# A change to a kernel

A Trainium2 kernel in raw Bass. Each change is traced through the code before it is run; then its result is given, and at the end why.

## The inputs

The reference program's inputs, by name, type and shape:

~~~text
x: float32 [32, 128, 128]
ctx_1024: float32 [32, 128, 128]
mask_BxS2_bf1: bool [32, 128]
g_xattn: float32 [2]
g_ffn: float32 [2]
L0_xattn_wq: float32 [128, 128]
L0_xattn_bq: float32 [128]
L0_xattn_wk: float32 [128, 128]
L0_xattn_bk: float32 [128]
L0_xattn_wv: float32 [128, 128]
L0_xattn_bv: float32 [128]
L0_xattn_wo: float32 [128, 128]
L0_xattn_bo: float32 [128]
L0_ffn_gate_w: float32 [128, 8]
L0_ffn_gate_b: float32 [8]
L0_ffn_w1: float32 [8, 128, 512]
L0_ffn_b1: float32 [8, 512]
L0_ffn_w2: float32 [8, 512, 128]
L0_ffn_b2: float32 [8, 128]
L1_xattn_Wq: float32 [128, 128]
L1_xattn_bq: float32 [128]
L1_xattn_Wk: float32 [128, 128]
L1_xattn_bk: float32 [128]
L1_xattn_Wv: float32 [128, 128]
L1_xattn_bv: float32 [128]
L1_xattn_Wo: float32 [128, 128]
L1_xattn_bo: float32 [128]
L1_ffn_W1: float32 [8, 128, 512]
L1_ffn_b1: float32 [8, 512]
L1_ffn_W2: float32 [8, 512, 128]
L1_ffn_b2: float32 [8, 128]
L1_ffn_Wr: float32 [128, 8]
L1_ffn_br: float32 [8]
~~~

## The kernel

This version passes the check below. Parts that the changes do not touch are left out, as marked.

~~~python
import numpy as np
from contextlib import ExitStack
import concourse.bass as bass
from concourse import mybir
from concourse.alu_op_type import AluOpType as ALU
class Tile:
    def __init__(self, layer, lap, v):
        self.layer, self.lap, self.v = layer, lap, v
    def at(self, k):
        v = self.v + k
        return Tile(self.layer, self.lap + v // 4, v % 4)
    @property
    def i(self):
        return self.lap * 4 + self.v
    @property
    def u(self):
        return self.v % 2
    def count(self, n_tiles):
        return self.lap * 4 + (self.v + n_tiles * self.layer)
    def laps2(self, n_tiles):
        return self.lap * 2 + (self.v // 2 + self.layer * len(range(self.u, n_tiles, 2)))
    def laps4(self, n_tiles):
        return self.lap + self.layer * len(range(self.v, n_tiles, 4))
class Group:
    def __init__(self, layer, turn, ring):
        self.layer, self.turn, self.ring = layer, turn, ring
    def at(self, k):
        r = self.ring + k
        return Group(self.layer, self.turn + r // 3, r % 3)
    @property
    def g(self):
        return self.turn * 3 + self.ring
    def count(self, n_groups):
        return self.turn * 3 + (self.ring + n_groups * self.layer)
    def laps(self, n_groups):
        return self.turn + self.layer * len(range(self.ring, n_groups, 3))
def wait(eng, sem, value):
    if isinstance(value, int) and value <= 0:
        return
    eng.wait_ge(sem, value)
def alone(eng, sem, value):
    wait(eng, sem, value)
    if not isinstance(value, int):
        eng.nop(nofuse=True)
def flamingo_kernel(nc, x, ctx_1024, mask_BxS2_bf1, g_xattn, g_ffn,
# ... lines 46 to 51 left out
    ACT = mybir.ActivationFunctionType
    AX = mybir.AxisListType.X
    NB, S, DM = x.shape
    H, DK = 16, 8
    GB = 2
    NG = NB // GB
    W = GB * S
    NP = H // 2
    PRODUCTS = [(0, 0), (0, 1), (0, 2), (1, 0), (1, 1), (2, 0)]
    NPR = len(PRODUCTS)
    RUNS = [(0, 3), (3, 2), (5, 1)]
    RP = 2 * NPR * DK
    RS = RP + 3
    RT = RS + 6
    E, F = L0_ffn_w1.shape[0], L0_ffn_w1.shape[2]
    FC = F // 128
    T = 128
    NT = NB * S // T + E - 1
    EPS = 1e-5
    SCALE = float(np.float32(1.0) / np.sqrt(np.float32(DK)))
    FILL = 1e8
# ... lines 73 to 76 left out
    with stack:
        def sb(name, shape, dt=f32):
            return stack.enter_context(nc.sbuf_tensor(name, shape, dt))
        def sem(name):
            return stack.enter_context(nc.semaphore(name))
        def row(ap):
            return ap.rearrange("(a n) -> a n", a=1)
# ... lines 84 to 99 left out
        mask8 = sb("mask8", [NB, S], u8)
        mval = sb("mval", [NB, S])
        mparts = sb("mparts", [NB, 3, S], bf16)
        mres = sb("mres", [NB, S])
        B1, B2, W2 = F, F + FC, F + FC + DM
        EW = W2 + FC * DM
        ex = sb("ex", [128, E, EW])
# ... lines 107 to 133 left out
        XR = 4
# ... lines 135 to 142 left out
        Qst = [sb(f"Qst{j}", [128, NP, 2, GB, S], bf16) for j in range(3)]
        Kst = [sb(f"Kst{j}", [128, NP, GB, S], bf16) for j in range(3)]
        Vm = [sb(f"Vm{j}", [128, GB, 4, 128]) for j in range(3)]
# ... lines 146 to 153 left out
        P = sb("P", [128, 4, 512])
# ... lines 155 to 158 left out
        R = sb("R", [128, GB, 128])
# ... lines 160 to 166 left out
        SB = [stack.enter_context(nc.psum_tensor(f"SB{i}", [128, 512], f32)) for i in range(2)]
        ST = [stack.enter_context(nc.psum_tensor(f"ST{i}", [128, 512], f32)) for i in range(2)]
        PV = [stack.enter_context(nc.psum_tensor(f"PV{i}", [128, 512], f32)) for i in range(2)]
        M = [stack.enter_context(nc.psum_tensor(f"M{i}", [128, 512], f32)) for i in range(2)]
        q_dram = nc.dram_tensor("q_parts", [3, 3, 2 * DK, NP * 2 * W], bf16, kind="Internal").ap()
        k_dram = nc.dram_tensor("k_parts", [3, 3, 2 * DK, NP * W], bf16, kind="Internal").ap()
        m_dram = nc.dram_tensor("mask_parts", [3, NB * S], bf16, kind="Internal").ap()
        xn2_dram = nc.dram_tensor("tokens_normed", [NB * S, DM], f32, kind="Internal").ap()
        y_dram = nc.dram_tensor("expert_outputs", [NB * S + NT * T, DM], f32, kind="Internal").ap()
        s_ex, s_b1l, s_b1t, s_b1s = (sem(n) for n in ("experts_loaded", "b1_loaded", "b1_transposed", "b1_stored"))
        s_ri, s_rt = sem("route_constants"), sem("route_steps")
# ... lines 178 to 180 left out
        s_sg = sem("stage_filled")
# ... lines 182 to 186 left out
        s_w, s_x, s_b, s_mk = sem("w_loaded"), sem("x_loaded"), sem("small_loaded"), sem("mask_loaded")
        s_c = [sem(f"ctx_loaded{j}") for j in range(3)]
        s_bk = sem("bias_columns_loaded")
        s_id, s_cst, s_set = sem("ident_steps"), sem("constants_ready"), sem("setup_steps")
        s_tg, s_wtp, s_wte, s_wo_s = sem("tanh_ready"), sem("w_transposed"), sem("w_stored"), sem("out_w_scaled")
        s_mst, s_mpw = sem("mask_steps"), sem("mask_parts_written")
# ... lines 193 to 204 left out
        s_ns, s_mTp, s_mTe = sem("max_split"), sem("max_transposed"), sem("max_stored")
        s_md = [sem(f"max_rows_loaded{b}") for b in range(GB)]
        s_st, s_exp, s_pv = sem("shifted_scores_done"), sem("exp_done"), sem("pv_done")
        s_rec, s_nrm, s_wo, s_xa = sem("recip_done"), sem("ctx_normed"), sem("out_proj_done"), sem("x_added")
        s_xb = sem("out_bias_added")
        s_st2, s_pw2, s_xn2 = sem("norm2_stats"), sem("norm2_rstd"), sem("xn2_ready")
        s_q0, s_dz, s_bT, s_bp, s_bc = (sem(n) for n in ("q_rows_zero", "dram_zeroed", "bias_transposed", "bias_permuted", "bias_columns"))
        s_qz, s_kz = sem("q_stacks_zero"), sem("k_stacks_set")
        s_x2k = sem("xn2_kept")
        s_x2T, s_x2Te, s_lg, s_lga = sem("xn2T_done"), sem("xn2T_stored"), sem("logits_done"), sem("logits_stored")
        s_out = sem("out_written")
        expert_ins = [(L0_ffn_w1, L0_ffn_b1, L0_ffn_w2, L0_ffn_b2), (L1_ffn_W1, L1_ffn_b1, L1_ffn_W2, L1_ffn_b2)]
        NXD = 8
        def span(gr_):
            return bass.ds(gr_.g * GB, GB) if not isinstance(gr_.g, int) else slice(gr_.g * GB, gr_.g * GB + GB)
        def tokens(gr_):
            n = GB * S
            return bass.ds(gr_.g * n, n) if not isinstance(gr_.g, int) else slice(gr_.g * n, gr_.g * n + n)
        def one(index):
            return bass.ds(index, 1) if not isinstance(index, int) else slice(index, index + 1)
        def cols(gr_):
            return bass.ds(gr_.g * W, W) if not isinstance(gr_.g, int) else slice(gr_.g * W, gr_.g * W + W)
        def turns(layer, step):
            def parts(g):
                return {"A0": -5 <= g <= NG - 6, "A1": -4 <= g <= NG - 5, "A2": -3 <= g <= NG - 4,
                        "A3": -2 <= g <= NG - 3, "B": -1 <= g <= NG - 2, "C": 0 <= g <= NG - 1, "D": 1 <= g <= NG, "D2": 2 <= g <= NG + 1}
            first, rounds = 2, (NG - 5) // 3
            for g in range(-5, first):
                step(Group(layer, g // 3, g % 3), **parts(g))
            yield rounds, lambda i: [step(Group(layer, i + (first + u) // 3, (first + u) % 3), **parts(first))
                                     for u in range(3)]
            for g in range(first + 3 * rounds, NG + 2):
                step(Group(layer, g // 3, g % 3), **parts(g))
        def experts(eng, L, step):
            for i in range(-2, 2):
                step(Tile(L, i // 4, i % 4), T2=True, F1=i >= -1, F2=i >= 0)
            rounds = (NT - 4) // 4
            with eng.Fori(0, rounds) as h:
                for u in range(2, 6):
                    step(Tile(L, h + u // 4, u % 4), T2=True, F1=True, F2=True)
            for i in range(2 + 4 * rounds, NT):
                step(Tile(L, i // 4, i % 4), T2=i + 2 < NT, F1=i + 1 < NT, F2=True)
        def attention(eng, layer, step):
            for n, body in turns(layer, step):
                with eng.Fori(0, n) as i:
                    body(i)
        block = stack.enter_context(nc.Block())
        @block.sync
        def _(sp):
            for L in range(2):
                for n in range(4):
                    sp.dma_start(wnat[:, 4 * L + n, :], wqkvo[L][n]).then_inc(s_w, 16)
            for n in range(NXD):
                k = NB // NXD
                sp.dma_start(x_sb[:, n * k:(n + 1) * k, :], x[n * k:(n + 1) * k].rearrange("b s d -> s b d")).then_inc(s_x, 16)
            sp.dma_start(maskrep[:, :], mask_BxS2_bf1.rearrange("b s -> (b s)").partition_broadcast(128)).then_inc(s_mk, 16)
            sp.dma_start(mask8[:, :], mask_BxS2_bf1).then_inc(s_mk, 16)
            def expert_loads(L):
                w1, b1, w2, b2 = expert_ins[L]
                sp.dma_start(ex[:, :, 0:F], w1.rearrange("e p n -> p e n")).then_inc(s_ex, 16)
                for c in range(FC):
                    sp.dma_start(ex[:, :, W2 + c * DM:W2 + (c + 1) * DM],
                                 w2[:, c * 128:(c + 1) * 128, :].rearrange("e p n -> p e n")).then_inc(s_ex, 16)
                sp.dma_start(ex[:, :, B2:W2], b2.partition_broadcast(128)).then_inc(s_ex, 16)
            for L in range(2):
                sp.dma_start(b1n[:, L, :], expert_ins[L][1].rearrange("e (c p) -> (e c) p", p=128)).then_inc(s_b1l, 16)
            expert_loads(0)
            sp.wait_ge(s_qz, 1)
            for j in range(3):
                sp.dma_start(q_dram[j].rearrange("t r n -> (t r) n"), Qst[0][0:6 * DK].rearrange("r p s b q -> r (p s b q)")
                             ).then_inc(s_dz, 16)
            sp.wait_ge(s_mst, 5)
            sp.dma_start(m_dram.rearrange("r (b k) -> b r k", b=NB), mparts[:, :, :]).then_inc(s_mpw, 16)
            def max_rows(gr_, b):
                alone(sp, s_mTe, gr_.count(NG) * GB + b + 1)
                for s in range(2):
                    sp.dma_start(Qst[gr_.ring][RS + 3 * s:RS + 3 * s + 3, :, s, b, :],
                                 mT[24 * s:24 * s + 24, b, :]).then_inc(s_md[b], 16)
            def rows_load(gr_, N):
                alone(sp, s_xu, (N - 2) * GB)
                sp.dma_start(yg[gr_.ring][:, :, :], y_dram[tokens(gr_)].rearrange("(b s) d -> s b d", s=S)
                             ).then_inc(s_yg[gr_.ring], 16)
            def step(c, A0, A1, A2, A3, B, C, D, D2):
# ... lines 288 to 290 left out
                if A3:
# ... lines 292 to 303 left out
                    if l.layer == 1:
                        src = m_dram[:, cols(l)].rearrange("r (o n) -> r o n", o=1).to_broadcast([3, NP, W])
                        sp.dma_start(Kst[j][RP:RS].rearrange("r p b k -> r p (b k)"), src).then_inc(s_kr[j], 16)
                if A1:
                    alone(sp, s_cTp, a1.count(NG) - 2)
                    sp.dma_start(cg[a1.ring][:, :, :], ctx_1024[span(a1)].rearrange("b s d -> s b d")).then_inc(s_c[a1.ring], 16)
                if A2:
                    j, N = a.ring, a.count(NG)
                    if isinstance(a.g, int) and a.g == 0:
                        sp.wait_ge(s_cst, 12)
                        sp.wait_ge(s_kz, 6)
                        sp.wait_ge(s_mpw, 16)
                        sp.wait_ge(s_dz, 48)
                    alone(sp, s_s, (N - 3) * 8 + 8)
                    alone(sp, s_qs, N + 1)
                    for s in range(2):
                        sp.dma_start(q_dram[j][:, s * DK:(s + 1) * DK, :].rearrange("t d (p s n) -> s (d p) t n", p=NP, s=2)[s],
                                     qp[64 * s:64 * s + 64, :, :]).then_inc(s_qw[j], 16)
                if B:
                    max_rows(s1, 0)
                if A2:
                    alone(sp, s_ks, N + 1)
                    sp.dma_start(k_dram[j].rearrange("t r (p n) -> (r p) t n", p=NP), kp[:, :, :]).then_inc(s_kw[j], 16)
                if D:
                    alone(sp, s_xn2, d.count(NG) + 1)
                    sp.dma_start(xn2_dram[tokens(d)].rearrange("(b s) d -> s b d", s=S), xn2g[:, :, :]).then_inc(s_x2k, 16)
                if A0 and a0.layer == 1:
                    rows_load(a0, a0.g)
            for L in range(2):
                if L == 1:
                    for u in range(2):
                        sp.wait_ge(s_ysw[u], len(range(u, NT, 2)) * 16)
                attention(sp, L, step)
                if L == 0:
                    sp.wait_ge(s_sg, NT)
                    expert_loads(1)
            for u in range(2):
                sp.wait_ge(s_ysw[u], 2 * len(range(u, NT, 2)) * 16)
            for g in range(NG):
                rows_load(Group(2, g // 3, g % 3), NG + g)
            sp.wait_ge(s_out, NG * 16)
        def k_loads(gr_):
            plain, masked = len(RUNS) * 16, (len(RUNS) + 1) * 16
            if gr_.layer == 0:
                return (gr_.turn + 1) * plain
            return len(range(gr_.ring, NG, 3)) * plain + (gr_.turn + 1) * masked
        @block.gpsimd
        def _(pool):
            pool.memset(ident[:, :], 0.0).then_inc(s_id, 1)
            pool.memset(ones_m[:, :, :], 0.0).then_inc(s_id, 1)
            pool.memset(half[:, :], -0.5).then_inc(s_cst, 1)
            pool.wait_ge(s_id, 2)
            pool.affine_select(out=ident[:, :], in_=ident[:, :], compare_op=ALU.not_equal, fill=1.0, base=0,
                               pattern=[[-1, 128]], channel_multiplier=1).then_inc(s_id, 1)
            for j in range(3):
                if j == 0:
                    pool.memset(Qst[j][:, :, :, :, :], 0.0).then_inc(s_qz, 1)
                pool.memset(Vm[j][:, :, :, :], 0.0).then_inc(s_cst, 1)
            for k in range(4):
                pool.memset(ones_m[:, k, 8 * k:8 * k + 8], 1.0).then_inc(s_cst, 1)
            pool.wait_ge(s_id, 3)
            pool.tensor_copy(identb[:, :], ident[:, :]).then_inc(s_cst, 1)
            def split(src, res, parts, steps, base, done):
                pool.tensor_copy(parts(0), src).then_inc(steps, 1)
                pool.wait_ge(steps, base + 1)
                pool.tensor_tensor(res, src, parts(0), ALU.subtract).then_inc(steps, 1)
                alone(pool, steps, base + 2)
                pool.tensor_copy(parts(1), res).then_inc(steps, 1)
                pool.wait_ge(steps, base + 3)
                pool.tensor_tensor(parts(2), res, parts(1), ALU.subtract).then_inc(done, 1)
            def rests(src, res, parts, rounded, rest, done, N):
                pool.wait_ge(rounded, 2 * N + 1)
                pool.tensor_tensor(res, src, parts[:, 0, :], ALU.subtract).then_inc(rest, 1)
                pool.wait_ge(rounded, 2 * N + 2)
                pool.tensor_tensor(parts[:, 2, :], res, parts[:, 1, :], ALU.subtract).then_inc(done, 1)
            def max_split(gr_, b):
                n = gr_.count(NG) * GB + b
                pool.wait_ge(s_max, gr_.count(NG) * 8 + 4 * b + 4)
                alone(pool, s_mTp, n - 1)
                split(negm[:, b, :, :], nres[:, b, :, :], lambda t: negp[:, b, :, t, :], s_ni, n * 3, s_ns)
            def rstd(stats, mv, ve, rs, s_stat, s_v, s_pw, N):
                alone(pool, s_stat, N + 1)
                pool.tensor_scalar_add(ve[:, :], mv[:, :, 1], EPS).then_inc(s_v, 1)
                pool.wait_ge(s_v, N + 1)
                pool.tensor_tensor(rs[:, :], ve[:, :], half[:, :], ALU.pow).then_inc(s_pw, 1)
            def step(c, A0, A1, A2, A3, B, C, D, D2):
# ... lines 390 to 392 left out
                if A3:
                    pool.wait_ge(s_xn, l.count(NG) + 1)
                    pool.tensor_tensor(x_sb[:, span(l), :], x_sb[:, span(l), :],
                                       bor[:, l.layer:l.layer + 1, :].to_broadcast([128, GB, DM]), ALU.add).then_inc(s_xb, 1)
                if A1:
                    rstd(st1, mv1, ve1, rs1, s_ag1, s_v1, s_pw1, a1.count(NG))
                if A2:
                    N = a.count(NG)
# ... lines 401 to 405 left out
                if A2:
                    rests(Kf[:, :], kres[:, :], kp, s_ki, s_kt, s_ks, N)
            pool.iota(e_int[:, :, :], pattern=[[0, NB], [1, E]], base=0, channel_multiplier=0).then_inc(s_ri, 1)
            pool.iota(t_int[:, :, :], pattern=[[1, NT], [0, E]], base=0, channel_multiplier=0).then_inc(s_ri, 1)
            pool.memset(tri[:, :], 1.0).then_inc(s_ri, 1)
            pool.wait_ge(s_ri, 3)
            pool.affine_select(out=tri[:, :], in_=tri[:, :], compare_op=ALU.is_gt, fill=0.0, base=0,
                               pattern=[[1, 128]], channel_multiplier=-1).then_inc(s_ri, 1)
            pool.memset(ones[:, :], 1.0).then_inc(s_ri, 1)
            pool.iota(count_i[:, :], pattern=[[1, 128]], base=0, channel_multiplier=0).then_inc(s_ri, 1)
            pool.iota(q1_i[:, :], pattern=[[0, 1]], base=1, channel_multiplier=1).then_inc(s_ri, 1)
            pool.iota(spare_i[:, :], pattern=[[T, NT]], base=NB * S + 1, channel_multiplier=1).then_inc(s_ri, 1)
            pool.wait_ge(s_wo_s, 5)
            def read_tile(t):
                alone(pool, s_ixr, t.count(NT) + 1)
                pool.indirect_dma_start(
                    out=xs[t.v][:, :], out_offset=None, in_=xn2_dram[:, :],
                    in_offset=bass.IndirectOffsetOnAxis(ap=ixr[t.v][:, :], axis=0)).then_inc(s_xl[t.v], 16)
            def slot_step(t, T2, F1, F2):
                if isinstance(t.i, int) and t.i == -2:
                    for k in range(2, 4):
                        read_tile(t.at(k))
                if not isinstance(t.i, int) or t.i + 4 < NT:
                    read_tile(t.at(4))
                if F2:
                    alone(pool, s_ixw, t.count(NT) + 1)
                    alone(pool, s_fy, t.count(NT) + 1)
                    pool.indirect_dma_start(
                        out=y_dram[:, :], out_offset=bass.IndirectOffsetOnAxis(ap=ixw[t.u][:, :], axis=0),
                        in_=ys[t.u][:, :], in_offset=None).then_inc(s_ysw[t.u], 16)
# ... lines 436 to 440 left out
        def _(act):
            for L in range(2):
                for n in (0, 1):
                    act.dma_start(bnat[2 * L + n:2 * L + n + 1, :], row(bqkvo[L][n])).then_inc(s_bk, 16)
                act.dma_start(bvr[:, L, :], bqkvo[L][2].partition_broadcast(128)).then_inc(s_b, 16)
                act.dma_start(bor[:, L, :], bqkvo[L][3].partition_broadcast(128)).then_inc(s_b, 16)
                act.dma_start(gw[:, L, :], gates[L][0]).then_inc(s_b, 16)
                act.dma_start(gb[:, L, :], gates[L][1].partition_broadcast(128)).then_inc(s_b, 16)
            act.dma_start(gr[:, 0:2], g_xattn.partition_broadcast(128)).then_inc(s_b, 16)
            act.dma_start(gr[:, 2:4], g_ffn.partition_broadcast(128)).then_inc(s_b, 16)
            act.wait_ge(s_b, 10 * 16)
            act.activation(tg[:, :], gr[:, :], ACT.Tanh).then_inc(s_tg, 1)
            def first_part(gr_, src, parts, ready, written, each, rounded):
                N = gr_.count(NG)
                act.wait_ge(ready, N + 1)
                if not (isinstance(N, int) and N == 0):
                    before = Group(0, (NG - 1) // 3, (NG - 1) % 3) if isinstance(gr_.g, int) and gr_.g == 0 else gr_.at(-1)
                    act.wait_ge(written[before.ring], (before.laps(NG) + 1) * each)
                act.activation(parts[:, 0, :], src[:, :], ACT.Copy).then_inc(rounded, 1)
            def second_part(gr_, res, parts, rest, rounded):
                act.wait_ge(rest, gr_.count(NG) + 1)
                act.activation(parts[:, 1, :], res[:, :], ACT.Copy).then_inc(rounded, 1)
            def keep_max(gr_, b):
                n = gr_.count(NG) * GB + b
                act.wait_ge(s_mTp, n + 1)
                wait(act, s_md[b], (gr_.count(NG)) * 32)
                act.activation(mT[:, b, :], M[b][0:48, 0:64].bitcast(bf16), ACT.Copy).then_inc(s_mTe, 1)
            def step(c, A0, A1, A2, A3, B, C, D, D2):
                s, a, d = c.at(1), c.at(3), c.at(-1)
                for n in range(8):
# ... lines 471 to 533 left out
            for g in range(NG):
                act.wait_ge(s_xu, (NG + g + 1) * GB)
                act.dma_start(out[g * GB:g * GB + GB].rearrange("b s d -> s b d"),
                              x_sb[:, g * GB:g * GB + GB, :]).then_inc(s_out, 16)
        @block.vector
        def _(dve):
            for j in range(3):
                dve.memset(Kst[j][96:128, :, :, :], 1.0).then_inc(s_kz, 1)
                dve.wait_ge(s_kz, 2 * j + 1)
                dve.memset(Kst[j][96:96 + 3, :, :, :], 0.0).then_inc(s_kz, 1)
                if j == 0:
                    dve.wait_ge(s_qz, 1)
                else:
                    dve.memset(Qst[j][96:128, :, :, :, :], 0.0).then_inc(s_q0, 1)
                    dve.wait_ge(s_q0, j)
                dve.memset(Qst[j][96:96 + 3, :, :, :, :], 1.0).then_inc(s_cst, 1)
            for L in range(2):
                for n in range(4):
                    m = 4 * L + n
                    dve.wait_ge(s_wtp, m + 1)
                    src = M[m % 2][:, 0:128]
                    if n < 2:
# ... lines 556 to 564 left out
            for s in range(2):
                last = dve.tensor_copy(bperm[:, :].rearrange("p (s d k e) -> p s d k e", s=2, d=DK, k=4)[:, s],
                                       bnat[:, :].rearrange("p (e s k d) -> p s d k e", s=2, d=DK, k=4)[:, s])
            last.then_inc(s_bp, 1)
            dve.wait_ge(s_bT, 1)
            dve.tensor_copy(bcol[:, :], M[0][:, 0:4]).then_inc(s_bc, 1)
            dve.wait_ge(s_bc, 1)
            for L in range(2):
                dve.tensor_scalar(wT[:, 4 * L + 3, :], wT[:, 4 * L + 3, :], tg[:, L:L + 1], None, ALU.mult).then_inc(s_wo_s, 1)
                dve.tensor_scalar(bor[:, L, :], bor[:, L, :], tg[:, L:L + 1], None, ALU.mult).then_inc(s_wo_s, 1)
            dve.tensor_scalar(bcol[:, :].rearrange("p (l n) -> p l n", n=2)[:, :, 0],
                              bcol[:, :].rearrange("p (l n) -> p l n", n=2)[:, :, 0], SCALE, None, ALU.mult).then_inc(s_wo_s, 1)
            dve.wait_ge(s_mk, 32)
            dve.tensor_scalar(mval[:, :], mask8[:, :], FILL, -FILL, ALU.mult, ALU.add).then_inc(s_mst, 1)
            dve.wait_ge(s_mst, 1)
            dve.tensor_copy(mparts[:, 0, :], mval[:, :]).then_inc(s_mst, 1)
            dve.wait_ge(s_mst, 2)
            dve.tensor_tensor(mres[:, :], mval[:, :], mparts[:, 0, :], ALU.subtract).then_inc(s_mst, 1)
            dve.wait_ge(s_mst, 3)
            dve.tensor_copy(mparts[:, 1, :], mres[:, :]).then_inc(s_mst, 1)
            dve.wait_ge(s_mst, 4)
            dve.tensor_tensor(mparts[:, 2, :], mres[:, :], mparts[:, 1, :], ALU.subtract).then_inc(s_mst, 1)
            def norm(gr_, b):
                n = gr_.count(NG) * GB + b
                dve.wait_ge(s_pv, gr_.count(NG) * 8 + 4 * b + 4)
                dve.reciprocal(R[:, b, :], PV[b][:, 128:256]).then_inc(s_rec, 1)
                dve.wait_ge(s_rec, n + 1)
                wait(dve, s_wo, n - 1)
                dve.tensor_tensor(cT[:, b, :], PV[b][:, 0:128], R[:, b, :], ALU.mult).then_inc(s_nrm, 1)
            def x_add(gr_, b):
                n = gr_.count(NG) * GB + b
                dve.wait_ge(s_wo, n + 1)
                dve.wait_ge(s_xb, gr_.count(NG) + 1)
                at = one(gr_.g * GB + b)
                dve.tensor_tensor(x_sb[:, at, :], x_sb[:, at, :],
                                  PV[b][:, 256:384].rearrange("p (o n) -> p o n", o=1), ALU.add).then_inc(s_xa, 1)
            def x_update(gr_, layer, N, j):
                dve.wait_ge(s_yg[j], (gr_.turn + 1 + (layer - 1) * len(range(j, NG, 3))) * 16)
                for b in range(GB):
                    at = one(gr_.g * GB + b)
                    dve.scalar_tensor_tensor(x_sb[:, at, :], yg[j][:, b:b + 1, :], gate[:, at], x_sb[:, at, :],
                                             ALU.mult, ALU.add).then_inc(s_xu, 1)
            def stats(gr_, st, mv, s_stat, s_agg, s_used, N):
                alone(dve, s_used, N)
                for b in range(GB):
                    dve.bn_stats(st[:, b, :], x_sb[:, one(gr_.g * GB + b), :].rearrange("p o n -> p (o n)")).then_inc(s_stat, 1)
                for b in range(GB):
                    alone(dve, s_stat, N * GB + b + 1)
                    last = dve.bn_aggr(mv[:, b, :], st[:, b, :])
                last.then_inc(s_agg, 1)
            def normed(gr_, mv, rs, to, done):
                for b in range(GB):
                    last = dve.tensor_scalar(to(b), x_sb[:, one(gr_.g * GB + b), :], mv[:, b, 0:1], rs[:, b:b + 1],
                                             ALU.subtract, ALU.mult)
                last.then_inc(done, 1)
            def step(c, A0, A1, A2, A3, B, C, D, D2):
                s, l, a, d, e, a1 = c.at(1), c.at(2), c.at(3), c.at(-1), c.at(-2), c.at(4)
                for n in range(8):
# ... lines 623 to 631 left out
                    if n == 0:
                        if D2:
                            dve.wait_ge(s_lg, e.count(NG) + 1)
                            dve.tensor_tensor(logits[:, span(e), :], M[1][:, 0:GB * E].rearrange("p (b e) -> p b e", e=E),
                                              gb[:, e.layer:e.layer + 1, :].to_broadcast([128, GB, E]), ALU.add).then_inc(s_lga, 1)
                        if D:
                            x_add(d, 0)
                    if n == 1 and D:
                        norm(d, 1)
                    if n == 2:
                        if A1:
                            if a1.layer == 0:
                                dve.wait_ge(s_x, 16 * NXD)
                            else:
                                x_update(a1, 1, a1.g, a1.ring)
                                alone(dve, s_xu, (a1.g + 1) * GB)
                            stats(a1, st1, mv1, s_st1, s_ag1, s_xn, a1.count(NG))
                    if n == 3 and A1:
                        dve.wait_ge(s_pw1, a1.count(NG) + 1)
                        wait(dve, s_xT, a1.count(NG))
                        normed(a1, mv1, rs1, lambda b: xn[:, b:b + 1, :], s_xn)
                    if n == 4 and D:
                        x_add(d, 1)
                    if n == 3 and A2 and a.layer == 1:
                        dve.wait_ge(s_k, a.count(NG) + 1)
                        wait(dve, s_ks, a.count(NG))
                        dve.scalar_tensor_tensor(Kf[:, :], M[0][:, 0:W], bcol[:, 3:4], maskrep[:, cols(a)],
                                                 ALU.add, ALU.mult).then_inc(s_kf, 1)
                    if n == 4:
                        if A3:
# ... lines 662 to 670 left out
                    if n == 4:
                        if D:
                            alone(dve, s_xa, (d.count(NG) + 1) * GB)
                            stats(d, st2, mv2, s_st2, s_ag2, s_xn2, d.count(NG))
                    if n == 5 and C:
                        norm(c, 0)
                    if n == 5:
                        if D:
                            dve.wait_ge(s_pw2, d.count(NG) + 1)
                            wait(dve, s_x2T, d.count(NG))
                            wait(dve, s_x2k, d.count(NG) * 16)
                            normed(d, mv2, rs2, lambda b: xn2g[:, b:b + 1, :], s_xn2)
            def route(L):
                R0 = L * 16
                n = [R0]
                def then(ins):
                    n[0] += 1
                    ins.then_inc(s_rt, 1)
                    dve.wait_ge(s_rt, n[0])
                dve.wait_ge(s_b1s, L + 1)
                if L == 1:
                    dve.wait_ge(s_sg, NT)
                dve.tensor_copy(ex[:, :, B1:B2], b1T[:, L, :].rearrange("p (e c) -> p e c", c=FC)).then_inc(s_b1s, 1)
                dve.wait_ge(s_lga, NG * (L + 1))
                every = lambda a: a.rearrange("p (b o) -> p b o", o=1).to_broadcast([128, NB, E])
# ... lines 696 to 706 left out
                then(dve.tensor_reduce(cnt[:, :], tot[:, :, :], AX, ALU.add))
                dve.tensor_scalar(cnt_i[:, 0, :], cnt[:, :], float(T - 1), None, ALU.add).then_inc(s_set, 1)
                dve.wait_ge(s_set, L * 5 + 1)
                dve.tensor_scalar(cnt_i[:, 1, :], cnt_i[:, 0, :], T.bit_length() - 1, None, ALU.arith_shift_right).then_inc(s_set, 1)
                dve.wait_ge(s_set, L * 5 + 2)
                dve.tensor_copy(tiles[:, :], cnt_i[:, 1, :]).then_inc(s_set, 1)
                dve.wait_ge(s_set, L * 5 + 3)
                dve.tensor_tensor_scan(cumt[:, :], ones[:, 0:E], tiles[:, :], 0.0, ALU.mult, ALU.add).then_inc(s_set, 1)
                dve.tensor_tensor_scan(cumn[:, :], ones[:, 0:E], cnt[:, :], 0.0, ALU.mult, ALU.add).then_inc(s_set, 1)
                dve.wait_ge(s_set, L * 5 + 5)
                then(dve.tensor_tensor(off[:, :], cumt[:, :], tiles[:, :], ALU.subtract))
# ... lines 718 to 725 left out
                assert n[0] == R0 + 16
                dve.tensor_reduce(slot_f[:, :], pos[:, :, :].rearrange("p e b -> p b e"), AX, ALU.add).then_inc(s_sl, 1)
                dve.tensor_tensor(past[:, :, :], t_row[:, :, :],
                                  cumt[0:1, :].rearrange("p (o e) -> p o e", o=1).to_broadcast([1, NT, E]), ALU.is_ge).then_inc(s_sl, 1)
                dve.wait_ge(s_sl, L * 4 + 2)
                dve.tensor_copy(slot_i[:, :], slot_f[:, :]).then_inc(s_sl, 1)
                dve.tensor_reduce(texp_f[:, :], past[:, :, :], AX, ALU.add).then_inc(s_sl, 1)
                dve.wait_ge(s_sl, L * 4 + 4)
                if L == 1:
                    dve.wait_ge(s_sg, NT)
                dve.tensor_scalar(texp[:, :], texp_f[:, :], float(E - 1), None, ALU.min).then_inc(s_slot, 1)
                I0 = L * 9
                dve.tensor_scalar(within_i[:, :], slot_i[:, :], T - 1, None, ALU.bitwise_and).then_inc(s_inv, 1)
# ... lines 739 to 744 left out
                counting = lambda n: count_f[:, 0:n].rearrange("p (o n) -> p o n", o=1).to_broadcast([128, NB, n])
                dve.tensor_tensor(at_tile[:, :, :], counting(NT), spread(tile[:, :], NT), ALU.is_equal).then_inc(s_oh, 1)
                dve.wait_ge(s_slot, L + 1)
                dve.wait_ge(s_oh, L * 4 + 1)
                dve.tensor_tensor(token_parts[:, :, 0, :], at_tile[:, :, :], spread(count_f[:, 0:NB], NT), ALU.mult).then_inc(s_oh, 1)
                dve.tensor_tensor(at_slot[:, :, :], counting(T), spread(within[:, :], T), ALU.is_equal).then_inc(s_oh, 1)
                dve.wait_ge(s_id1, L + 1)
                dve.tensor_copy(row1[:, :], M[0][:, NT:2 * NT]).then_inc(s_inv, 1)
                dve.wait_ge(s_inv, I0 + 5)
                dve.scalar_tensor_tensor(id1[:, :], M[0][:, 0:NT], float(S), row1[:, :], ALU.mult, ALU.add).then_inc(s_inv, 1)
                dve.wait_ge(s_inv, I0 + 6)
                dve.tensor_scalar(idx[:, :, 0], id1[:, :], 1.0, -1.0, ALU.max, ALU.add).then_inc(s_inv, 1)
                dve.tensor_scalar(empty[:, :], id1[:, :], 0.0, None, ALU.is_equal).then_inc(s_inv, 1)
                dve.wait_ge(s_inv, I0 + 8)
                dve.tensor_tensor(empty[:, :], empty[:, :], spare[:, :], ALU.mult).then_inc(s_inv, 1)
                dve.wait_ge(s_inv, I0 + 9)
                dve.scalar_tensor_tensor(idx[:, :, 1], id1[:, :], -1.0, empty[:, :], ALU.add, ALU.add).then_inc(s_tok, 1)
                dve.wait_ge(s_tok, L + 1)
                dve.wait_ge(s_rx, L + 1)
                dve.tensor_reduce(gsum[:, :], expd[:, :, :], AX, ALU.add).then_inc(s_gt, 1)
                dve.wait_ge(s_gt, L * 3 + 1)
                dve.reciprocal(gate[:, :], gsum[:, :]).then_inc(s_gt, 1)
                dve.wait_ge(s_gt, L * 3 + 2)
                dve.tensor_scalar(gate[:, :], gate[:, :], tg[:, 2 + L:3 + L], None, ALU.mult).then_inc(s_gt, 1)
                dve.wait_ge(s_gt, L * 3 + 3)
            def read_index(t):
                wait(dve, s_ft, t.count(NT) - 3)
                dve.tensor_copy(ixr[t.v][:, :], idx[:, one(t.i), 0]).then_inc(s_ixr, 1)
            def slot_step(t, T2, F1, F2):
# ... lines 774 to 778 left out
                if T2:
                    t2 = t.at(2)
                    e = dve.value_load(texp[0:1, one(t2.i)], min_val=0, max_val=E - 1)
                    wait(dve, s_fy, t2.count(NT) - 3)
                    dve.tensor_copy(stg[t2.v][:, :], ex[:, bass.ds(e, 1), :].rearrange("p o n -> p (o n)")).then_inc(s_sg, 1)
                if F2:
                    n = t.count(NT)
                    dve.wait_ge(s_f2, n + 1)
                    wait(dve, s_ysw[t.u], t.laps2(NT) * 16)
                    dve.tensor_copy(ixw[t.u][:, :], idx[:, one(t.i), 1]).then_inc(s_ixw, 1)
                    dve.tensor_tensor(ys[t.u][:, :], ST[t.u][:, 0:DM], stg[t.v][:, B2:W2], ALU.add).then_inc(s_fy, 1)
            dve.wait_ge(s_ri, 2)
            dve.tensor_copy(e_row[:, :, :], e_int[:, :, :]).then_inc(s_rk, 1)
            dve.tensor_copy(t_row[:, :, :], t_int[:, :, :]).then_inc(s_rk, 1)
            dve.wait_ge(s_ri, 8)
            dve.tensor_copy(count_f[:, :], count_i[:, :]).then_inc(s_rk, 1)
            dve.tensor_copy(q1[:, :], q1_i[:, :]).then_inc(s_rk, 1)
            dve.tensor_copy(spare[:, :], spare_i[:, :]).then_inc(s_rk, 1)
            dve.wait_ge(s_b1t, 1)
            dve.tensor_copy(b1T[:, :, :], M[1][:, 0:2 * E * FC].rearrange("p (l n) -> p l n", l=2)).then_inc(s_b1s, 1)
            dve.wait_ge(s_rk, 5)
            for L in range(2):
                attention(dve, L, step)
                route(L)
                dve.wait_ge(s_ex, (L + 1) * 6 * 16)
                dve.wait_ge(s_b1s, L + 2)
                experts(dve, L, slot_step)
            for g in range(NG):
                x_update(Group(2, g // 3, g % 3), 2, NG + g, g % 3)
        @block.tensor
        def _(pe):
# ... lines 810 to 813 left out
                wait(pe, s_wte, m - 1)
                pe.transpose(M[m % 2][:, 0:128], wnat[:, m, :], ident[:, :]).then_inc(s_wtp, 1)
            pe.wait_ge(s_wte, 8)
            pe.wait_ge(s_bp, 1)
            pe.transpose(M[0][:, 0:4], bperm[:, :], ident[0:4, 0:4]).then_inc(s_bT, 1)
            pe.wait_ge(s_wo_s, 5)
            pe.wait_ge(s_cst, 12)
            pe.wait_ge(s_kz, 6)
            pe.wait_ge(s_b1l, 32)
            for L in range(2):
                last = pe.transpose(M[1][:, 32 * L:32 * L + 32], b1n[:, L, :], ident[0:32, 0:32])
            last.then_inc(s_b1t, 1)
            pe.wait_ge(s_b1s, 1)
            def scores(gr_, n):
                m, b, k = gr_.count(NG) * 8 + n, n // 4, n % 4
                if n == 0:
                    pe.wait_ge(s_qr[gr_.ring], (gr_.laps(NG) + 1) * len(RUNS) * 16)
                    pe.wait_ge(s_kr[gr_.ring], k_loads(gr_))
                wait(pe, s_max, m - 1)
                q, kk = Qst[gr_.ring], Kst[gr_.ring]
                for e in range(2):
                    for s in range(2):
                        c0 = (2 * e + s) * 128
                        last = pe.matmul(SB[n % 2][:, c0:c0 + 128], q[0:RS, 2 * k + e, s, b, :], kk[0:RS, 2 * k + e, b, :],
                                         start=True, stop=True)
                last.then_inc(s_s, 1)
            def shifted(gr_, n):
                m, b, k = gr_.count(NG) * 8 + n, n // 4, n % 4
                if k == 0:
                    pe.wait_ge(s_md[b], (gr_.count(NG) + 1) * 32)
                wait(pe, s_exp, m - 1)
                for e in range(2):
                    last = pe.matmul(ST[n % 2][:, 256 * e:256 * e + 256], Kst[gr_.ring][0:RT, 2 * k + e, b, :],
                                     Qst[gr_.ring][0:RT, 2 * k + e, :, b, :], start=True, stop=True)
                last.then_inc(s_st, 1)
# ... lines 849 to 862 left out
            def out_proj(gr_, b):
                pe.wait_ge(s_nrm, gr_.count(NG) * GB + b + 1)
                pe.matmul(PV[b][:, 256:384], cT[:, b, :], wT[:, 4 * gr_.layer + 3, :], start=True, stop=True).then_inc(s_wo, 1)
            def max_rows(gr_, b):
                alone(pe, s_ns, gr_.count(NG) * GB + b + 1)
                pe.transpose(M[b][0:48, 0:64].bitcast(bf16), negp[:, b, :, :, :].rearrange("q s t p -> q (s t p)"),
                             identb[:, :]).then_inc(s_mTp, 1)
            def step(c, A0, A1, A2, A3, B, C, D, D2):
                s, l, a, d, e = c.at(1), c.at(2), c.at(3), c.at(-1), c.at(-2)
                N = a.count(NG)
                for n in range(8):
# ... lines 874 to 898 left out
                    if n == 1 and C:
                        wait(pe, s_lga, c.count(NG) - 1)
                        wait(pe, s_vm, c.count(NG) + 2 if A3 else NG * (c.layer + 1))
                        max_rows(c, 1)
                    if n == 1 and A2:
# ... lines 904 to 915 left out
                    if n == 4 and A3:
                        wait(pe, s_mTe, c.count(NG) * GB + 2)
                        pe.wait_ge(s_cTe, N + 1 if A2 else NG * (l.layer + 1))
                        for b in range(GB):
                            last = pe.matmul(M[1][:, 128 * b:128 * b + 128], cgT[l.ring][:, 128 * b:128 * b + 128], wT[:, 4 * l.layer + 2, :],
# ... lines 921 to 938 left out
            def slot_step(t, T2, F1, F2):
# ... lines 940 to 945 left out
                if F1:
                    t1 = t.at(1)
                    n = t1.count(NT)
                    pe.wait_ge(s_fte, n + 1)
                    pe.wait_ge(s_sg, n + 1)
                    wait(pe, s_fg, n - 1)
                    for c in range(FC):
# ... lines 953 to 964 left out
            for L in range(2):
                attention(pe, L, step)
                pe.wait_ge(s_rt, L * 16 + 6)
                pe.wait_ge(s_ri, 5)
                pe.wait_ge(s_xa, NB * (L + 1))
                pe.matmul(PV[0][:, 0:256], tri[:, :], chosen[:, :, :].rearrange("p b e -> p (b e)"), start=True, stop=True)
# ... lines 971 to 984 left out
_INS = ["x", "ctx_1024", "mask_BxS2_bf1", "g_xattn", "g_ffn",
# ... lines 986 to 989 left out
def kernel(**inputs):
# ... lines 991 to 996 left out
    for name in _INS:
# ... lines 998 to 1001 left out
        args.append(nc.dram_tensor(f"in_{name}_dram", a.shape, _mybir.dt.from_np(a.dtype), kind="ExternalInput").ap())
    out = nc.dram_tensor("out_0_dram", inputs["x"].shape, _mybir.dt.float32, kind="ExternalOutput").ap()
# ... lines 1004 to 1007 left out
~~~

## The check

Each version is built for the chip and then run in the instruction-level simulator with its race detector on. The run must end, and the outputs must be finite and agree with the reference within bounds. A version can fail by a data race, a semaphore race, a deadlock, NaN or inf, wrong values, a read of memory that it has not written, or a refusal by the build. The simulator fills memory that was never written with NaN and refuses most reads of bytes that still belong to an earlier tile.

## Change 1, to the kernel above

~~~diff
--- before.py
+++ after.py
@@ -208,13 +208,17 @@
         s_rec, s_nrm, s_wo, s_xa = sem("recip_done"), sem("ctx_normed"), sem("out_proj_done"), sem("x_added")
         s_xb = sem("out_bias_added")
         s_st2, s_pw2, s_xn2 = sem("norm2_stats"), sem("norm2_rstd"), sem("xn2_ready")
-        s_q0, s_dz, s_bT, s_bp, s_bc = (sem(n) for n in ("q_rows_zero", "dram_zeroed", "bias_transposed", "bias_permuted", "bias_columns"))
-        s_qz, s_kz = sem("q_stacks_zero"), sem("k_stacks_set")
+        s_dz, s_bT, s_bp, s_bc = (sem(n) for n in ("dram_zeroed", "bias_transposed", "bias_permuted", "bias_columns"))
+        s_qz, s_kz, s_rows = sem("q_stack_zero"), sem("stack_ends_set"), sem("standing_rows_set")
         s_x2k = sem("xn2_kept")
         s_x2T, s_x2Te, s_lg, s_lga = sem("xn2T_done"), sem("xn2T_stored"), sem("logits_done"), sem("logits_stored")
         s_out = sem("out_written")
         expert_ins = [(L0_ffn_w1, L0_ffn_b1, L0_ffn_w2, L0_ffn_b2), (L1_ffn_W1, L1_ffn_b1, L1_ffn_W2, L1_ffn_b2)]
-        NXD = 8
+        NEX = 2 * FC + 1
+        EX_STEPS = list(range(-1, 2)) + list(range(NG - 5, NG + 1))
+        assert len(EX_STEPS) == NEX
+        TWO_ONES = float(np.array([0x3F803F80], np.uint32).view(np.float32)[0])
+        NXD = 4
         def span(gr_):
             return bass.ds(gr_.g * GB, GB) if not isinstance(gr_.g, int) else slice(gr_.g * GB, gr_.g * GB + GB)
         def tokens(gr_):
@@ -259,22 +263,23 @@
                 sp.dma_start(x_sb[:, n * k:(n + 1) * k, :], x[n * k:(n + 1) * k].rearrange("b s d -> s b d")).then_inc(s_x, 16)
             sp.dma_start(maskrep[:, :], mask_BxS2_bf1.rearrange("b s -> (b s)").partition_broadcast(128)).then_inc(s_mk, 16)
             sp.dma_start(mask8[:, :], mask_BxS2_bf1).then_inc(s_mk, 16)
-            def expert_loads(L):
+            def expert_load(L, part):
                 w1, b1, w2, b2 = expert_ins[L]
-                sp.dma_start(ex[:, :, 0:F], w1.rearrange("e p n -> p e n")).then_inc(s_ex, 16)
-                for c in range(FC):
+                c = part % FC
+                if part < FC:
+                    sp.dma_start(ex[:, :, c * 128:(c + 1) * 128],
+                                 w1[:, :, c * 128:(c + 1) * 128].rearrange("e p n -> p e n")).then_inc(s_ex, 16)
+                elif part < 2 * FC:
                     sp.dma_start(ex[:, :, W2 + c * DM:W2 + (c + 1) * DM],
                                  w2[:, c * 128:(c + 1) * 128, :].rearrange("e p n -> p e n")).then_inc(s_ex, 16)
-                sp.dma_start(ex[:, :, B2:W2], b2.partition_broadcast(128)).then_inc(s_ex, 16)
+                else:
+                    sp.dma_start(ex[:, :, B2:W2], b2.partition_broadcast(128)).then_inc(s_ex, 16)
             for L in range(2):
                 sp.dma_start(b1n[:, L, :], expert_ins[L][1].rearrange("e (c p) -> (e c) p", p=128)).then_inc(s_b1l, 16)
-            expert_loads(0)
             sp.wait_ge(s_qz, 1)
             for j in range(3):
                 sp.dma_start(q_dram[j].rearrange("t r n -> (t r) n"), Qst[0][0:6 * DK].rearrange("r p s b q -> r (p s b q)")
                              ).then_inc(s_dz, 16)
-            sp.wait_ge(s_mst, 5)
-            sp.dma_start(m_dram.rearrange("r (b k) -> b r k", b=NB), mparts[:, :, :]).then_inc(s_mpw, 16)
             def max_rows(gr_, b):
                 alone(sp, s_mTe, gr_.count(NG) * GB + b + 1)
                 for s in range(2):
@@ -310,9 +315,6 @@
                 if A2:
                     j, N = a.ring, a.count(NG)
                     if isinstance(a.g, int) and a.g == 0:
-                        sp.wait_ge(s_cst, 12)
-                        sp.wait_ge(s_kz, 6)
-                        sp.wait_ge(s_mpw, 16)
                         sp.wait_ge(s_dz, 48)
                     alone(sp, s_s, (N - 3) * 8 + 8)
                     alone(sp, s_qs, N + 1)
@@ -329,14 +331,17 @@
                     sp.dma_start(xn2_dram[tokens(d)].rearrange("(b s) d -> s b d", s=S), xn2g[:, :, :]).then_inc(s_x2k, 16)
                 if A0 and a0.layer == 1:
                     rows_load(a0, a0.g)
+                if isinstance(c.g, int) and c.g in EX_STEPS:
+                    expert_load(c.layer, EX_STEPS.index(c.g))
             for L in range(2):
                 if L == 1:
+                    sp.wait_ge(s_mst, 5)
+                    sp.dma_start(m_dram.rearrange("r (b k) -> b r k", b=NB), mparts[:, :, :]).then_inc(s_mpw, 16)
+                    sp.wait_ge(s_mpw, 16)
                     for u in range(2):
                         sp.wait_ge(s_ysw[u], len(range(u, NT, 2)) * 16)
+                    sp.wait_ge(s_sg, NT)
                 attention(sp, L, step)
-                if L == 0:
-                    sp.wait_ge(s_sg, NT)
-                    expert_loads(1)
             for u in range(2):
                 sp.wait_ge(s_ysw[u], 2 * len(range(u, NT, 2)) * 16)
             for g in range(NG):
@@ -355,14 +360,13 @@
             pool.wait_ge(s_id, 2)
             pool.affine_select(out=ident[:, :], in_=ident[:, :], compare_op=ALU.not_equal, fill=1.0, base=0,
                                pattern=[[-1, 128]], channel_multiplier=1).then_inc(s_id, 1)
-            for j in range(3):
-                if j == 0:
-                    pool.memset(Qst[j][:, :, :, :, :], 0.0).then_inc(s_qz, 1)
-                pool.memset(Vm[j][:, :, :, :], 0.0).then_inc(s_cst, 1)
+            pool.memset(Qst[0][:, :, :, :, :].rearrange("r p s b q -> r (p s b q)").bitcast(f32), 0.0).then_inc(s_qz, 1)
             for k in range(4):
                 pool.memset(ones_m[:, k, 8 * k:8 * k + 8], 1.0).then_inc(s_cst, 1)
             pool.wait_ge(s_id, 3)
             pool.tensor_copy(identb[:, :], ident[:, :]).then_inc(s_cst, 1)
+            for j in range(3):
+                pool.memset(Vm[j][:, :, :, :], 0.0).then_inc(s_cst, 1)
             def split(src, res, parts, steps, base, done):
                 pool.tensor_copy(parts(0), src).then_inc(steps, 1)
                 pool.wait_ge(steps, base + 1)
@@ -415,6 +419,12 @@
             pool.iota(count_i[:, :], pattern=[[1, 128]], base=0, channel_multiplier=0).then_inc(s_ri, 1)
             pool.iota(q1_i[:, :], pattern=[[0, 1]], base=1, channel_multiplier=1).then_inc(s_ri, 1)
             pool.iota(spare_i[:, :], pattern=[[T, NT]], base=NB * S + 1, channel_multiplier=1).then_inc(s_ri, 1)
+            pool.wait_ge(s_ri, 8)
+            for j in range(3):
+                pool.memset(Kst[j][96:128, :, :, :].rearrange("r p b k -> r (p b k)").bitcast(f32), TWO_ONES).then_inc(s_kz, 1)
+                if j > 0:
+                    pool.memset(Qst[j][96:128, :, :, :, :].rearrange("r p s b q -> r (p s b q)").bitcast(f32), 0.0).then_inc(s_kz, 1)
+            pool.wait_ge(s_kz, 5)
             pool.wait_ge(s_wo_s, 5)
             def read_tile(t):
                 alone(pool, s_ixr, t.count(NT) + 1)
@@ -537,16 +547,6 @@
                               x_sb[:, g * GB:g * GB + GB, :]).then_inc(s_out, 16)
         @block.vector
         def _(dve):
-            for j in range(3):
-                dve.memset(Kst[j][96:128, :, :, :], 1.0).then_inc(s_kz, 1)
-                dve.wait_ge(s_kz, 2 * j + 1)
-                dve.memset(Kst[j][96:96 + 3, :, :, :], 0.0).then_inc(s_kz, 1)
-                if j == 0:
-                    dve.wait_ge(s_qz, 1)
-                else:
-                    dve.memset(Qst[j][96:128, :, :, :, :], 0.0).then_inc(s_q0, 1)
-                    dve.wait_ge(s_q0, j)
-                dve.memset(Qst[j][96:96 + 3, :, :, :, :], 1.0).then_inc(s_cst, 1)
             for L in range(2):
                 for n in range(4):
                     m = 4 * L + n
@@ -574,16 +574,13 @@
                 dve.tensor_scalar(bor[:, L, :], bor[:, L, :], tg[:, L:L + 1], None, ALU.mult).then_inc(s_wo_s, 1)
             dve.tensor_scalar(bcol[:, :].rearrange("p (l n) -> p l n", n=2)[:, :, 0],
                               bcol[:, :].rearrange("p (l n) -> p l n", n=2)[:, :, 0], SCALE, None, ALU.mult).then_inc(s_wo_s, 1)
-            dve.wait_ge(s_mk, 32)
-            dve.tensor_scalar(mval[:, :], mask8[:, :], FILL, -FILL, ALU.mult, ALU.add).then_inc(s_mst, 1)
-            dve.wait_ge(s_mst, 1)
-            dve.tensor_copy(mparts[:, 0, :], mval[:, :]).then_inc(s_mst, 1)
-            dve.wait_ge(s_mst, 2)
-            dve.tensor_tensor(mres[:, :], mval[:, :], mparts[:, 0, :], ALU.subtract).then_inc(s_mst, 1)
-            dve.wait_ge(s_mst, 3)
-            dve.tensor_copy(mparts[:, 1, :], mres[:, :]).then_inc(s_mst, 1)
-            dve.wait_ge(s_mst, 4)
-            dve.tensor_tensor(mparts[:, 2, :], mres[:, :], mparts[:, 1, :], ALU.subtract).then_inc(s_mst, 1)
+            def standing_rows():
+                for j in range(3):
+                    if j == 0:
+                        dve.wait_ge(s_qz, 1)
+                    dve.wait_ge(s_kz, 2 * j + 1)
+                    dve.memset(Kst[j][96:96 + 3, :, :, :].rearrange("r p b k -> r (p b k)").bitcast(f32), 0.0).then_inc(s_rows, 1)
+                    dve.memset(Qst[j][96:96 + 3, :, :, :, :].rearrange("r p s b q -> r (p s b q)").bitcast(f32), TWO_ONES).then_inc(s_rows, 1)
             def norm(gr_, b):
                 n = gr_.count(NG) * GB + b
                 dve.wait_ge(s_pv, gr_.count(NG) * 8 + 4 * b + 4)
@@ -650,9 +647,11 @@
                         dve.wait_ge(s_pw1, a1.count(NG) + 1)
                         wait(dve, s_xT, a1.count(NG))
                         normed(a1, mv1, rs1, lambda b: xn[:, b:b + 1, :], s_xn)
+                    if n == 4 and isinstance(c.g, int) and c.g == -4 and c.layer == 0:
+                        standing_rows()
                     if n == 4 and D:
                         x_add(d, 1)
-                    if n == 3 and A2 and a.layer == 1:
+                    if n == 4 and A2 and a.layer == 1:
                         dve.wait_ge(s_k, a.count(NG) + 1)
                         wait(dve, s_ks, a.count(NG))
                         dve.scalar_tensor_tensor(Kf[:, :], M[0][:, 0:W], bcol[:, 3:4], maskrep[:, cols(a)],
@@ -680,6 +679,17 @@
                             wait(dve, s_x2T, d.count(NG))
                             wait(dve, s_x2k, d.count(NG) * 16)
                             normed(d, mv2, rs2, lambda b: xn2g[:, b:b + 1, :], s_xn2)
+            def mask_parts():
+                dve.wait_ge(s_mk, 32)
+                dve.tensor_scalar(mval[:, :], mask8[:, :], FILL, -FILL, ALU.mult, ALU.add).then_inc(s_mst, 1)
+                dve.wait_ge(s_mst, 1)
+                dve.tensor_copy(mparts[:, 0, :], mval[:, :]).then_inc(s_mst, 1)
+                dve.wait_ge(s_mst, 2)
+                dve.tensor_tensor(mres[:, :], mval[:, :], mparts[:, 0, :], ALU.subtract).then_inc(s_mst, 1)
+                dve.wait_ge(s_mst, 3)
+                dve.tensor_copy(mparts[:, 1, :], mres[:, :]).then_inc(s_mst, 1)
+                dve.wait_ge(s_mst, 4)
+                dve.tensor_tensor(mparts[:, 2, :], mres[:, :], mparts[:, 1, :], ALU.subtract).then_inc(s_mst, 1)
             def route(L):
                 R0 = L * 16
                 n = [R0]
@@ -748,6 +758,8 @@
                 dve.wait_ge(s_oh, L * 4 + 1)
                 dve.tensor_tensor(token_parts[:, :, 0, :], at_tile[:, :, :], spread(count_f[:, 0:NB], NT), ALU.mult).then_inc(s_oh, 1)
                 dve.tensor_tensor(at_slot[:, :, :], counting(T), spread(within[:, :], T), ALU.is_equal).then_inc(s_oh, 1)
+                if L == 0:
+                    mask_parts()
                 dve.wait_ge(s_id1, L + 1)
                 dve.tensor_copy(row1[:, :], M[0][:, NT:2 * NT]).then_inc(s_inv, 1)
                 dve.wait_ge(s_inv, I0 + 5)
@@ -800,7 +812,7 @@
             for L in range(2):
                 attention(dve, L, step)
                 route(L)
-                dve.wait_ge(s_ex, (L + 1) * 6 * 16)
+                dve.wait_ge(s_ex, (L + 1) * NEX * 16)
                 dve.wait_ge(s_b1s, L + 2)
                 experts(dve, L, slot_step)
             for g in range(NG):
@@ -817,8 +829,7 @@
             pe.wait_ge(s_bp, 1)
             pe.transpose(M[0][:, 0:4], bperm[:, :], ident[0:4, 0:4]).then_inc(s_bT, 1)
             pe.wait_ge(s_wo_s, 5)
-            pe.wait_ge(s_cst, 12)
-            pe.wait_ge(s_kz, 6)
+            pe.wait_ge(s_cst, 9)
             pe.wait_ge(s_b1l, 32)
             for L in range(2):
                 last = pe.transpose(M[1][:, 32 * L:32 * L + 32], b1n[:, L, :], ident[0:32, 0:32])
@@ -827,6 +838,8 @@
             def scores(gr_, n):
                 m, b, k = gr_.count(NG) * 8 + n, n // 4, n % 4
                 if n == 0:
+                    if isinstance(gr_.g, int) and gr_.count(NG) == 0:
+                        pe.wait_ge(s_rows, 6)
                     pe.wait_ge(s_qr[gr_.ring], (gr_.laps(NG) + 1) * len(RUNS) * 16)
                     pe.wait_ge(s_kr[gr_.ring], k_loads(gr_))
                 wait(pe, s_max, m - 1)
~~~

### Trace

1. Inventory, in diff order.
- Semaphores: `s_q0` goes and `s_rows` comes. `NEX`, `EX_STEPS` and `TWO_ONES` are new, and `NXD` becomes 4.
- SP: `expert_load(L, part)` writes one part of `ex` per chosen step. The early `m_dram` write and the waits on `s_cst`, `s_kz`, `s_mpw` in A2 go. Before `attention(1)` come `s_mst`, the `m_dram` write, `s_mpw`, `s_ysw`, `s_sg`.
- Pool: `Qst[0]` is zeroed as f32, the `Vm` memsets move after `identb`, and `Kst[j]`, `Qst[1..2]` rows 96:128 are set after the iotas.
- DVE: the opening memsets of rows 96:99 move into `standing_rows()` at c.g = -4, n = 4. The layer 1 `Kf` op moves from n = 3 to n = 4. `mask_parts()` moves into `route(0)`. The `s_ex` wait uses `NEX`.
- PE: `s_cst` 9, no `s_kz`, and `s_rows` 6 before the first scores.

2. Sizes. The old wait `(L + 1) * 6 * 16` matches 1 + FC + 1 loads, so FC = 4 and NEX = 9. `b1n` transposes 32 rows, E*FC = 32, so E = 8. `PV[0][:, 0:256]` takes NB*E columns, so NB = 32 and NG = 16. The bf16 transpose of 128 columns gives S = 128. `EX_STEPS` is -1, 0, 1 and 11..16, nine entries, so the assert holds.

3. Are all nine steps traced with an integer g? `turns` has prologue -5..1. Rounds are (16-5)//3 = 3, and the tail is `range(2 + 9, 18)` = 11..17. Steps -1, 0, 1 fall in the prologue and 11..16 in the tail. Steps 2..10 come from the loop, where `c.g` is not an int. Each layer issues nine loads, 144 increments. DVE waits for 144, then 288. Layer 1 loads come after `s_sg` reaches NT, itself after DVE passed 144, so no layer 1 increment can fill the first wait.

4. Content of `ex`. Parts 0..3 fill columns 0:512 in slices of 128, parts 4..7 fill the four W2 slices, and part 8 fills B2:W2. B1:B2 is still DVE's copy in `route`. The regions tile `EW` without overlap. Overwrite in layer 1: NT = 32 + 7 = 39, and `sp.wait_ge(s_sg, NT)` precedes `attention(sp, 1, step)`. The 39 layer 0 staging copies, the readers of the weights, have finished by then.

5. Can SP's new waits close a cycle? `s_mst` reaches 5 in `route(0)`, where `mask_parts` needs `s_mk` 32 from loads issued at the start. SP has issued all of attention 0 by then, including the nine expert parts. `s_ysw` and `s_sg` need DVE's and Pool's layer 0 expert work, which needs from SP only what it has issued by then. The later position of the mask write does not block layer 0, since only `if l.layer == 1` reads `m_dram`. `s_mpw` 16 is waited before that read. The removed `s_mpw` wait is therefore replaced.

6. `s_cst` count. `half` 1, `ones_m` 4, `identb` 1, `Vm` 3: nine. The old 12 contained three DVE increments, now on `s_rows`. PE's wait for 9 needs every one, so the moved `Vm` memsets are still finished before PE starts the attention matmuls. The stores of V wait on those matmuls in the usual chain; their lines are partly left out.

7. Standing bytes. Pool increments `s_kz` as K0 = 1, K1 = 2, Q1 = 3, K2 = 4, Q2 = 5. DVE waits 1, 3, 5 for j = 0, 1, 2, so both stacks of j are set before rows 96:99 are rewritten. For j = 0, `s_qz` covers `Qst[0]`. Six increments reach `s_rows` 6. The DMA reading `Qst[0][0:48]` touches other partitions than DVE's 96:99.

8. Is the f32 view legal and exact? `Qst` has 8*2*2*128 = 4096 bf16 per partition, giving 2048 f32; `Kst` has 2048, giving 1024. The parity and alignment are right. `0x3F803F80` is an ordinary fp32, about 1.002, and the Trainium skill's page "DVE: scalar operands, raw-bit mode, write accounting and state across instructions" gives an instruction immediate as fp32, so both halves hold bf16 1.0. All these targets are SBUF, so PSUM's limit on Pool does not arise. Start partition 96 was already used.

9. Who touches the stacks before `s_rows`? SP's A3 loads appear to use rows 0:RP = 96 (partly left out), disjoint from 96:128, and `Qst[0]` was ordered by `sp.wait_ge(s_qz, 1)`. Its zero-source read is covered by `s_dz` 48 at a.g = 0, one step before the first A3. `max_rows` writes rows 99:105 after `s_mTe`, which descends from `s_ns`, `s_max` and the first scores. Those scores follow `s_rows` 6, and DVE reached that after `s_kz` 5. The condition `gr_.count(NG) == 0` is true at group 0 of layer 0, and later groups follow in PE's program order. The mask row DMA of layer 1 comes after `s_sg`, long after the DVE memsets.

10. Does `standing_rows` stall DVE for ever? Pool reaches the `s_kz` memsets after its own iotas, and `s_ri` counts e_int, t_int, tri, affine, ones, count, q1, spare = 8. Pool waits `s_wo_s` only after `s_kz` 5. No Pool wait in this stretch depends on attention. `Qst[0]`'s zeroing is at the start. No cycle.

11. The `Kf` move. At n = 4 DVE now does `x_add(d, 1)` first, which needs `s_wo`. Question: does PE wait for `s_kf`, or for something built on it, before `out_proj(d, 1)` or before the scores of n = 4? The printed PE waits at n = 4 with A3 are `s_mTe` and `s_cTe`, then a write to `M[1]`, while `Kf` reads `M[0]`. The user of `M[0]` that waits on `s_kf` is in lines left out. The printed lines contain no such cycle. Pool's and ACT's K parts still follow `s_kf` by semaphore, and DVE's `wait(dve, s_ks, ...)` on the previous group moves with the op. The read of `M[0]` lasts longer in time but is released by the same increment.

12. `mask_parts` in `route(0)`. The five ops keep their waits 1..4 in between, and `mparts`, `mres`, `mval` have no other printed user. The neighbours before and after use `at_slot` and `row1`, other bytes. `s_mst` is used once only, since the call is under `L == 0`.

13. `NXD` = 4: four loads of 8 batches, and DVE waits 16*NXD = 64. The name keeps both sides equal.

14. Weighing. Counts 9, 5, 6, 144 and 288 all resolve, and each removed wait has a replacement earlier than its first reader. The riskiest new access is the late writing of stack rows 96:128, closed by `pe.wait_ge(s_rows, 6)` behind `s_kz`. The remaining doubt is the moved `Kf` op against hidden PE waits, where a deadlock would be the form. A pass is forecast.

Verdict before the run: it passes the check (chance of passing: 83 in 100).

### Result

The version passed the check.

## Why change 1 passed

A near version failed with a data race:

~~~text
RaceCondition: Serialization hazard (Pool instruction with Q7 core 6 writing SBUF partitions 96-111 then Pool instruction with Q7 core 0 writing SBUF partitions 96-111): the earlier instruction is Pool instruction #15 and engine Pool is only synchronized with Pool instructions through #9 when the current instruction issues; two Q7 cores both reading, or both writing, the same 16 SBUF partitions at the same time can corrupt data and hang the Pool engine (seen on trn2 hardware). Make the Pool engine wait for the earlier instruction's completion before it issues the current one.
Earlier instruction:
[cut]
~~~

From that version to this one (the hunks that bear on the fault; 7 others are left out):

~~~diff
--- before.py
+++ after.py
@@ -367,8 +366,4 @@
             pool.wait_ge(s_id, 3)
             pool.tensor_copy(identb[:, :], ident[:, :]).then_inc(s_cst, 1)
-            for j in range(3):
-                pool.memset(Kst[j][96:128, :, :, :].rearrange("r p b k -> r (p b k)").bitcast(f32), TWO_ONES).then_inc(s_kz, 1)
-                if j > 0:
-                    pool.memset(Qst[j][96:128, :, :, :, :].rearrange("r p s b q -> r (p s b q)").bitcast(f32), 0.0).then_inc(s_kz, 1)
             for j in range(3):
                 pool.memset(Vm[j][:, :, :, :], 0.0).then_inc(s_cst, 1)
@@ -425,4 +420,10 @@
             pool.iota(q1_i[:, :], pattern=[[0, 1]], base=1, channel_multiplier=1).then_inc(s_ri, 1)
             pool.iota(spare_i[:, :], pattern=[[T, NT]], base=NB * S + 1, channel_multiplier=1).then_inc(s_ri, 1)
+            pool.wait_ge(s_ri, 8)
+            for j in range(3):
+                pool.memset(Kst[j][96:128, :, :, :].rearrange("r p b k -> r (p b k)").bitcast(f32), TWO_ONES).then_inc(s_kz, 1)
+                if j > 0:
+                    pool.memset(Qst[j][96:128, :, :, :, :].rearrange("r p s b q -> r (p s b q)").bitcast(f32), 0.0).then_inc(s_kz, 1)
+            pool.wait_ge(s_kz, 5)
             pool.wait_ge(s_wo_s, 5)
             def read_tile(t):
~~~

The easiest place to break is a Pool queue that mixes start partitions. Most printed Pool operands start at 0, where core 6 holds partitions 96-111. The new memsets on `Kst[j][96:128]` and `Qst[j][96:128]` start at 96. Cores are counted from the operand's start, so there core 0 writes 96-111. The GPSIMD page says consecutive Pool instructions are no barrier between cores. The message adds that two cores writing the same 16 partitions can corrupt data and hang the engine.

The near version issued `Kst[0][96:128]` right after `pool.tensor_copy(identb[:, :], ident[:, :])`, with no wait between. Its last wait, `pool.wait_ge(s_id, 3)`, reached only the `affine_select`. The likely pair is #15, the `identb` copy, and the first `Kst` memset. From #9 as the `affine_select`, one `Qst[0]` memset, four `ones_m` memsets and the copy give #15.

This version puts `pool.wait_ge(s_ri, 8)` first. The eighth increment belongs to the last iota, and each core takes its share in order, so the earlier `Vm` memsets are finished too. The five memsets share one start and one core map. `pool.wait_ge(s_kz, 5)` drains them before later Pool work starting at 0. The kernel before the change had no printed Pool operand starting at 96: DVE wrote those rows.

On a chip. No chip run of this version is shown, and a pass in the simulator leaves that open.

The trace in hindsight. The forecast was right, but no step tested the Q7 core overlap. Step 10 met the new waits and asked only about deadlock; step 14 named `pe.wait_ge(s_rows, 6)` as the key line, which orders PE, not the Pool cores.

Step 8, "Start partition 96 was already used": among the compute engines only by DVE in the printed lines (SP's DMA to `Kst[j][RP:RS]` starts there too); on Pool it is new.
Step 12, "`mparts`, `mres`, `mval` have no other printed user": SP's DMA to `m_dram` reads `mparts`, ordered by `sp.wait_ge(s_mst, 5)`, as step 5 shows.

The counts 9, 5, 6, 8, 144 and 288 recount correctly. Steps 6, 9 and 11 lean on left-out lines; the run settles the doubt about a deadlock from the moved `Kf` op, in the simulator only.

To carry over. When compute writes move onto the Pool queue with a different start partition, recount which Q7 core serves each 16 partitions, and look for a Pool wait on completion before the first such instruction and before Pool returns to the old start.
